# A change to a kernel

A Trainium2 kernel in raw Bass. Each change is traced through the code before it is run; then its result is given, and at the end why.

## The inputs

From the reference program:

~~~python
kernel_name = 'mk_audio_tower_d1_tok_aud1d512_r4_b42581'
~~~

The reference program's inputs, by name, type and shape:

~~~text
x: float32 [32, 120000]
L0_attn_nu: float32 [128]
L0_attn_theta: float32 [128]
L0_attn_gamma_real: float32 [128]
L0_attn_gamma_imag: float32 [128]
L0_ffn_Wr: float32 [128, 8]
L0_ffn_W1: float32 [8, 128, 512]
L0_ffn_b1: float32 [8, 512]
L0_ffn_W2: float32 [8, 512, 128]
L0_ffn_b2: float32 [8, 128]
~~~

## The kernel

This version passes the check below. Parts that the changes do not touch are left out, as marked.

~~~python
from contextlib import ExitStack
import numpy as np
import concourse.bass as bass
from concourse import mybir
ALU = mybir.AluOpType
ACT = mybir.ActivationFunctionType
AX = mybir.AxisListType
F32 = mybir.dt.float32
F16 = mybir.dt.float16
I32 = mybir.dt.int32
U16 = mybir.dt.uint16
P = 128
D = 128
# ... lines 14 to 17 left out
L = 120
# ... lines 19 to 23 left out
E, F, CAP = 8, 512, 1024
FC = F // P
GROUPS = ((0, 32), (32, 64), (64, 128))
# ... lines 27 to 41 left out
WOVEN = 2
# ... lines 43 to 46 left out
LAG = L - 1 + P
# ... lines 48 to 57 left out
def constants():
# ... lines 59 to 61 left out
    basis = (scale * np.cos(np.pi * (2.0 * t + 1.0) * k / (2.0 * D))).astype(np.float32)
# ... lines 63 to 65 left out
    block = np.arange(2 * P).reshape(2, P).T
    base = (block // CHUNKS) * FRAMES + (block % CHUNKS) * L
    unit = np.append(4.0 ** np.arange(ROUNDS - 1, -1, -1), 0.0)
# ... lines 69 to 77 stand in the diff
        "first_of_expert": (p[:, None] == np.arange(E)[None, :]),
        "slot_numbers": p[:, None] + P * np.arange(SLOT_TILES)[None, :],
# ... lines 80 to 84 left out
    table, at = [], {}
    n = 0
    for name, a in parts.items():
        a = np.ascontiguousarray(a, np.float32) if a.dtype != np.float32 else a
        at[name] = (n, n + a.shape[1])
        n += a.shape[1]
        table.append(a)
    return np.concatenate(table, axis=1), at
def half_constants():
# ... lines 94 to 97 left out
    parts = {
# ... lines 99 to 101 left out
        "ones": np.ones((P, P)),
# ... lines 103 to 105 left out
    at, n = {}, 0
    for name, a in parts.items():
        at[name] = (n, n + a.shape[1])
        n += a.shape[1]
    return np.concatenate([a.astype(np.float16) for a in parts.values()], axis=1), at
class Steps:
    def __init__(self, eng):
        self.eng, self.n, self.base = eng, 0, 0
    def one(self):
        self.n += 1
        return 1
    def all(self):
        return self.base + self.n
    def loop(self, start, end, per, peel=False):
        at = self.n
        first = start
        if peel:
            yield start
            assert self.n == at + per, (self.n - at, per)
            first = start + 1
        with self.eng.Fori(first, end) as i:
            self.base, self.n = i * per + (at - start * per), 0
            yield i
            assert self.n == per, (self.n, per)
        self.base, self.n = 0, at + (end - start) * per
# ... lines 131 to 136 left out
def due(value):
    return not isinstance(value, int) or value > 0
def build(nc, x, nu, theta, gamma_r, gamma_i, Wr, W1, b1, W2, b2, out):
    table, at = constants()
    const_dram = nc.inline_tensor(table, name="constants").ap()
# ... lines 142 to 145 left out
    answers = nc.dram_tensor("answers", [2, WEAVES, P * WOVEN], F32).ap()
# ... lines 147 to 152 stand in the diff
            return ctx.enter_context(nc.sbuf_tensor(name, shape, dt))
        const = sb("const", [P, NC1])
        cut = {n: const[:, a:b] for n, (a, b) in at.items()}
        wr_c = sb("wr_c", [P, E])
        mu = sb("mu", [P, 3, 3])
        mu_parts = sb("mu_parts", [P, 4])
# ... lines 159 to 167 left out
        woven = ring_all[:, :, :, :].rearrange("p a b c -> p (a b c)")[:, 0:(LAG + 2 * P) * WOVEN].rearrange(
# ... lines 169 to 175 left out
        wr_place = sb("wr_place", [P, 4, 4, E])
# ... lines 177 to 180 left out
        setup = sb("setup", [P, 6, L + P])
        behind = setup[:, :, :].rearrange("p a b -> p (a b)")[:, 6 * (L + P) - 2 * 20 * HB:]
        pairs_of = behind[:, 0:2 * 9 * HB].rearrange("p (r n) -> p r n", r=2)
        fours_of = behind[:, 2 * 9 * HB:2 * 20 * HB].rearrange("p (r n) -> p r n", r=2)
        par = sb("par", [P, 6])
# ... lines 186 to 189 left out
        w2_ring = sb("w2_ring", [P, 2, FC, D])
# ... lines 191 to 196 stand in the diff
                "xin": [xin_all[:, :, :, :].rearrange("p a b c -> p (a b c)"), 0],
                "setup": [setup[:, :, :].rearrange("p a b -> p (a b)"), 0]}
# ... lines 199 to 223 left out
        half_const = take("setup", half_table.shape[1] // 2).bitcast(F16)
# ... lines 225 to 238 left out
        scores, parts, weight = (take("setup", E * SLOT_TILES).rearrange("p (e m) -> p e m", m=SLOT_TILES)
# ... lines 240 to 249 left out
        banks = ctx.enter_context(nc.psum_tensor("banks", [P, 8, 512], F32))
# ... lines 251 to 253 left out
            return 4 + c % 4
# ... lines 255 to 260 stand in the diff
        rate_ready = sem("rate_ready")
        decay_ready = sem("decay_ready")
        reduced_ready = sem("reduced_ready")
        trig_ready = sem("trig_ready")
        tables_ready = sem("tables_ready")
# ... lines 266 to 268 left out
        wr_sum = sem("wr_sum")
        wr_ready = sem("wr_ready")
        kernel_ready = sem("kernel_ready")
        shift_ready = sem("shift_ready")
        woven_ready = sem("woven_ready")
        powers_ready = sem("powers_ready")
        dve_own = sem("dve_own")
# ... lines 276 to 289 left out
        mu_ready = sem("mu_ready")
        powers_of_mu = sem("powers_of_mu")
# ... lines 292 to 299 left out
        placed = sem("placed")
# ... lines 301 to 357 left out
        R_, ANG, RED, SIN, COS, Q = (setup[:, n, 0:NT] for n in range(6))
        KPAD = setup[:, 0, 0:L - 1 + P]
# ... lines 360 to 366 stand in the diff
                windows = bass.AP(woven.tensor, woven.offset + (SHIFTS - 1 - first) * WOVEN,
                                  [[WOVEN * step, WEAVES], [-WOVEN, PIECE], [1, REACH * WOVEN]])
                sp.dma_start(bass.AP(toeplitz.tensor, first * WEAVES * REACH * WOVEN,
                                     [[REACH * WOVEN, WEAVES], [WEAVES * REACH * WOVEN, PIECE], [1, REACH * WOVEN]]),
                             windows).then_inc(toeplitz_out, 16)
            def state_answers():
                sp.dma_start(bass.AP(answers.tensor, 0, [[P * WOVEN, WEAVES], [WEAVES * P * WOVEN, 2], [1, P * WOVEN]]),
                             bass.AP(woven.tensor, woven.offset + LAG * WOVEN,
                                     [[WOVEN * step, WEAVES], [P * WOVEN, 2], [1, P * WOVEN]])).then_inc(toeplitz_out, 16)
            def weights(e, slot):
                sp.dma_start(w1_ring[:, slot], bass.AP(W1.tensor, e * (D * F) + slot * D * F,
                                                       [[F, D], [1, F]])).then_inc(weights_in[slot], 16)
                sp.dma_start(w2_ring[:, slot], bass.AP(W2.tensor, e * (D * F) + slot * D * F,
                                                       [[D, P], [P * D, FC], [1, D]])).then_inc(weights_in[slot], 16)
            def load_pairs(slot, h, c, pairs=L // 2):
                for q in range(2):
                    sp.dma_start(xin[q * (L // 2):q * (L // 2) + pairs, slot],
                                 frame_pairs(h, c, q, pairs)).then_inc(x_in[slot], 16)
# ... lines 385 to 390 stand in the diff
                        if c == 4:
                            sp.wait_ge(woven_ready, WOVEN + 1)
# ... lines 393 to 396 left out
                else:
                    with sp.Fori(1, CHUNKS // 2 - 1) as cc:
                        for slot in range(2):
                            sp.wait_ge(xt_ready, 8 * cc + (4 * slot + 32 * h - 4))
                            load_pairs(slot, h, 2 * cc + slot)
                sp.wait_ge(xt_ready, 32 * h + 20)
# ... lines 403 to 406 left out
                sp.wait_ge(xt_ready, 32 * h + 24)
# ... lines 408 to 411 left out
                sp.dma_start(xin[last_pair, 1, :, 0:D + TAIL], tail).then_inc(x_in[1], 16)
                sp.dma_start(xin[last_pair, 1, :, D + TAIL:2 * D],
                             zeros_dram.rearrange("(a b) c -> a b c", a=2)).then_inc(x_in[1], 16)
                if h == 0:
                    sp.wait_ge(toeplitz_out, 16 * 7)
                def fill(i, slot, whole=False):
                    if due(8 * i + (2 * slot + 32 * h - 6)):
                        sp.wait_ge(y_ready, 8 * i + (2 * slot + 32 * h - 6))
                    sp.dma_start(ring[L:L + 2, slot].rearrange("p k t -> p (k t)"), bass.AP(
                        answers.tensor, i * (TURN * P) + slot * RING * P,
                        [[D * P, 2], [1, RING * P]])).then_inc(ring_in[slot], 16)
                    for first in range(0, L, SHIFTS):
                        zeros = 0 if whole else first
                        sp.dma_start(lags[first:first + SHIFTS, slot, :, zeros:L, :].rearrange("p g t w -> p g (t w)"), bass.AP(
                            toeplitz.tensor,
                            i * (TURN * REACH) + (slot * RING * REACH + (L - SHIFTS - first + zeros) * WOVEN),
# ... lines 428 to 431 left out
                def move_ends(g):
                    first, end = GROUPS[g]
                    sp.wait_ge(e_copied, 8 * h + end // 16)
                    for ri in range(2):
                        sp.dma_start(e2[first:end, ri, HB:COLS],
                                     ends[ri:97 + ri:32, first // 16:end // 16, :, 0:COLS - HB]).then_inc(e_moved[g], 16)
                def move_states(g):
                    first, end = GROUPS[g]
                    sp.wait_ge(s_ready, 2 * (3 * h + g + 1))
                    for ri in range(2):
                        sp.dma_start(xn[L + ri:L + ri + 1, first:end, :], s2[first:end, ri, :]).then_inc(s_moved[g], 16)
# ... lines 443 to 450 left out
                with sp.Fori(2, D // TURN) as i:
# ... lines 452 to 456 left out
                else:
                    sp.dma_start(b2_all[:, :, :].rearrange("p e d -> p (e d)"),
                                 bass.AP(b2.tensor, 0, [[0, P], [1, E * D]])).then_inc(vectors_in, 16)
                    sp.dma_start(wr_all[:, :, :].rearrange("p d e -> p (d e)"),
                                 bass.AP(Wr.tensor, 0, [[0, P], [1, E * D]])).then_inc(vectors_in, 16)
                    sp.dma_start(b1_rows[:, :], b1.rearrange("e (f p) -> (e f) p", p=P)).then_inc(vectors_in, 16)
                    sp.dma_start(half_const, half_dram).then_inc(vectors_in, 16)
                    for slot in range(2):
                        weights(0, slot)
                sp.wait_ge(y_added, 32 * (h + 1))
                def store_rows(c):
                    rows = LAST if c == CHUNKS - 1 else L
                    sp.dma_start(out_rows(h, c, rows), hid[0:rows, HB * c:HB * (c + 1), :]).then_inc(rows_out[c // 4], 16)
                for c in range(CHUNKS):
                    store_rows(c)
            sp.wait_ge(far_ready, 1)
            for h in range(2):
                sp.dma_start(bass.AP(away_dram.tensor, h * HB * PADDED, [[PADDED, HB], [ROWS * PADDED, E], [1, PADDED]]),
                             far[:, h * PADDED:(h + 1) * PADDED]).then_inc(far_out, 16)
            sp.wait_ge(far_out, 32)
            for part in range(2):
                sp.dma_start(gone[:, part:TB:2, :],
                             bass.AP(away_dram.tensor, part * P * L, [[L, P], [ROWS * PADDED, E], [1, L]])
                             ).then_inc(gone_in, 16)
            with sp.Fori(1, E // 2) as i:
                for slot in range(2):
                    sp.wait_ge(down_ready, i * 4 + (2 * slot - 2))
# ... lines 484 to 501 stand in the diff
                if due(it - 1):
                    act.wait_ge(scales_turned, it - 1)
                act.activation(wide[:, c % 2], small[:, c % 2, 4, :].unsqueeze(2).broadcast_to([L, HB, E]),
                               ACT.Copy).then_inc(wide_ready, 1)
            for h in range(2):
                def copy_xt(n, G):
                    act.wait_ge(xt_ready, G + 1)
                    if due(G - 1):
                        act.wait_ge(h_ready, G - 1)
                    act.activation(xt[:, n % 2], banks[:, n % 2, 0:4 * L].rearrange("p (a b) -> p a b", a=4),
                                   ACT.Copy).then_inc(xt_copied, 1)
                def copy_h(n, slot, G, cc):
                    act.wait_ge(h_ready, G + 1)
# ... lines 515 to 517 left out
                def normalise(c, slot, first, last):
                    if first == DVE_TILES:
                        act.wait_ge(nb_ready, c + (CHUNKS * h + 1))
                    for b in range(first, last):
# ... lines 522 to 527 left out
                def chunk(cc, slot, first=False, last=False):
                    G0 = 8 * cc + (4 * slot + 32 * h)
                    for n in range(4):
                        if not (last and n == 3):
                            copy_xt(n + 1, G0 + (n + 1))
# ... lines 533 to 538 stand in the diff
                    act.wait_ge(l_part, 4 * CHUNKS)
                copy_xt(0, 32 * h)
                if h:
                    act.wait_ge(rows_out[0], 64)
                chunk(0, 0, first=True)
                chunk(0, 1, last=h == 0)
                if h == 0:
                    act.wait_ge(woven_ready, 2)
                    for w in range(1, WOVEN):
                        act.wait_ge(shift_ready, w)
                        act.activation(woven[0:P - w, :, w], banks[0:P - w, 6 + w % 2, 0:LAG + 2 * P],
                                       ACT.Copy).then_inc(woven_ready, 1)
# ... lines 551 to 573 left out
                for c in range(CHUNKS):
                    for n in range(4):
                        G = 4 * c + n + 32 * h
                        act.wait_ge(t2_ready, G + 1)
                        if due(G - 1):
                            act.wait_ge(l_part, G - 1)
# ... lines 580 to 598 left out
            for phase, source in enumerate((upper, lower)):
                for i in turns(act, 0, ROUNDS // 2):
                    for k in range(2):
# ... lines 602 to 604 left out
                        act.wait_ge(sign_ready, 2 * i + (ROUNDS * phase + k + 1))
                        act.activation(counts[:, 2:3], sc[:, 7:8], ACT.Identity, scale=0.5, bias=sc[:, 6:7]
# ... lines 607 to 612 stand in the diff
            act.activation(sc[:, 7:8], sc[:, 7:8], ACT.Gelu)
# ... lines 614 to 644 left out
                    act.activation(parts[:, e:e + 2, :], scores[:, e:e + 2, :], ACT.Exp).then_inc(weight_ready, 2)
# ... lines 646 to 654 stand in the diff
                pe.wait_ge(raw_copied, it + 1)
                pe.transpose(banks[:, logit_bank(c), P:P + L],
                             wide[:, c % 2, :, :].rearrange("p b e -> p (b e)"),
                             cut["identity"][0:L, 0:L]).then_inc(scales_turned, 1)
            for h in range(2):
                def turn(n, G, cc, x1):
# ... lines 661 to 664 left out
                    if due(G - 1):
                        pe.wait_ge(xt_copied, G - 1)
                    spread_rows = banks[:, n % 2, 0:4 * L].rearrange("p (a q j f) -> p a f q j", a=2, q=2, f=2)
                    for i in range(4):
                        a, f = i // 2, i % 2
                        mm = pe.transpose(spread_rows[:, a, f], xin[:, n // 4, 2 * (n % 4) + a, f * D:(f + 1) * D],
# ... lines 671 to 676 stand in the diff
                    if h and n == 2:
                        pe.wait_ge(far_copied, CHUNKS - 2)
                    for i in range(4):
                        mm = pe.matmul(banks[0:L, 2 + n % 4, i * D:(i + 1) * D], xt[:, n % 2, i, :],
                                       cut["basis_t"], start=True, stop=True)
# ... lines 682 to 693 left out
                def shift(w):
                    if w > 2:
                        pe.wait_ge(woven_ready, w)
                    pe.matmul(banks[0:P - w, 6 + w % 2, 0:LAG], cut["identity"][:, w:P], KPAD, start=True, stop=True)
                    pe.matmul(banks[0:P - w, 6 + w % 2, LAG:LAG + 2 * P], cut["identity"][:, w:P],
# ... lines 699 to 704 stand in the diff
                else:
                    eight(0, 160 + 32, last_scales=True)
# ... lines 707 to 712 stand in the diff
                        pe.transpose(banks[0:L, 6 + n, 0:D], src[:, L + 1:NT],
                                     cut["identity"]).then_inc(turned_tables, 1)
# ... lines 715 to 721 left out
                for r in range(8):
                    if r >= 4 or due(8 * h):
                        pe.wait_ge(e_copied, 8 * h + max(r - 3, 0))
                    first, end = next(group for group in GROUPS if 16 * r < group[1])
                    for i in range(4):
                        for j in range(4):
                            k = first + (end - first) // 4 * j + 4 * (r - first // 16) + i
# ... lines 729 to 750 left out
                def turn2(n, c):
# ... lines 752 to 754 left out
                    for j in range(4):
                        mm = pe.transpose(banks[:, n % 2, j * L:(j + 1) * L], hid[:, c * HB + 4 * j + n, :],
                                          cut["identity"][0:L, 0:L])
# ... lines 758 to 768 left out
                pe.wait_ge(placed, 4)
# ... lines 770 to 786 left out
            pe.matmul(banks[:, 1, 0:P], cut["group"], peaks, start=True, stop=True).then_inc(peak_spread, 1)
            pe.wait_ge(vectors_in, 64)
            pe.transpose(banks[:, 2, 0:E * FC], b1_rows[:, :],
                         cut["identity"][0:E * FC, 0:E * FC]).then_inc(b1_turned, 1)
            pe.wait_ge(sum_ready, 1)
            pe.matmul(banks[:, 3, 0:1], cut["group"], sc[:, 4:5], start=True, stop=True).then_inc(sum_spread, 1)
# ... lines 793 to 798 left out
            pe.matmul(banks[:, 5, 0:E], cut["ones"], spread_in[:, 0, :], start=True, stop=True).then_inc(spread_done, 1)
            def offsets(pair):
# ... lines 801 to 807 left out
                pe.matmul(into[:, 8:10], half["ones"], last[:, 1, 0], start=False, stop=True).then_inc(offsets_ready, 1)
# ... lines 809 to 830 left out
            def ffn_turn(n):
                if n < 2 * E:
# ... lines 833 to 835 left out
                    for m in range(4):
                        mm = pe.transpose(banks[:, 0, m * P:(m + 1) * P], normed[:, n // 2 % 2, 4 * (n % 2) + m, :],
                                          cut["identity"])
# ... lines 839 to 861 left out
            for pair in range(PAIRS):
                offsets(pair)
                if pair == 0:
                    pe.wait_ge(spread_in_ready, 2)
                    pe.matmul(banks[:, 5, 2 * E:4 * E], cut["ones"],
# ... lines 867 to 887 left out
            down(2 * E - 1)
# ... lines 889 to 909 stand in the diff
                dve.tensor_scalar(Q, ANG, float(1 / TWO_PI), quarter, ALU.mult, ALU.add).then_inc(dve_own, own.one())
                dve.wait_ge(dve_own, own.all())
                dve.tensor_scalar(Q, Q, MAGIC, -MAGIC, ALU.add, ALU.add).then_inc(dve_own, own.one())
                src = ANG
                for part in (C1, C2, C3):
                    dve.wait_ge(dve_own, own.all())
                    dve.scalar_tensor_tensor(dst, Q, -part, src, ALU.mult, ALU.add).then_inc(dve_own, own.one())
                    src = dst
                if n:
                    dve.wait_ge(dve_own, own.all())
# ... lines 920 to 953 stand in the diff
                                       hid[:, bass.ds(c * HB + b, 1), :].rearrange("p a k -> p (a k)"))
                if n == 3:
                    ins.then_inc(dve_own, own.one())
            def moments(slots, ready, with_mean):
# ... lines 958 to 960 left out
                dve.tensor_tensor(diff, mean0, mean1, ALU.subtract).then_inc(dve_own, own.one())
                dve.scalar_tensor_tensor(total, sq0, D * EPS, sq1, ALU.add, ALU.add).then_inc(dve_own, own.one())
                if with_mean:
                    dve.tensor_tensor(mean_sum, mean0, mean1, ALU.add).then_inc(dve_own, own.one())
# ... lines 965 to 968 left out
                dve.tensor_tensor(var, diff, total, ALU.add).then_inc(ready, slots.stop - slots.start)
            def scaled(h, c):
                it = c + CHUNKS * h
                dve.wait_ge(scales_turned, it + 1)
# ... lines 973 to 978 stand in the diff
                        ins = dve.tensor_scalar(xn[0:L, :, bass.ds(c * HB + b, 1)].rearrange("p k a -> p (k a)"),
                                                hid[:, bass.ds(c * HB + b, 1), :].rearrange("p a k -> p (a k)"),
                                                small[:, slot, 4, b:b + 1], small[:, slot, 6, b:b + 1],
                                                ALU.mult, ALU.add)
# ... lines 983 to 987 left out
                def front(cc, slot, first=False, last=False):
                    c = 2 * cc + slot
                    it = c + CHUNKS * h
                    for n in range(4):
                        dve.wait_ge(h_copied, 4 * it + (n + 1))
                        halves_stats(c, slot, n)
                        if n == 1 and not first:
                            bias(c - 1, 1 - slot)
                        if n == 1 and first and h:
                            scaled(0, CHUNKS - 1)
                        if n == 1 and not first:
# ... lines 999 to 1005 left out
                    if not (first or last):
                        dve.wait_ge(nb_ready, c + CHUNKS * h)
                        normalise(c - 1, 1 - slot)
# ... lines 1009 to 1015 stand in the diff
                front(CHUNKS // 2 - 1, 0)
                front(CHUNKS // 2 - 1, 1, last=True)
                bias(CHUNKS - 1, 1)
                def doubled(part, level, far_back, near, dst, done, count):
                    dve.scalar_tensor_tensor(dst, far_back, mu[part, level, 0:1], near,
                                             ALU.mult, ALU.add).then_inc(dve_own, own.one())
                    dve.wait_ge(dve_own, own.all())
                    for ri in range(2):
                        m = (2, 1)[ri]
                        dve.scalar_tensor_tensor(dst[:, ri], far_back[:, 1 - ri], mu[part, level, m:m + 1], dst[:, ri],
                                                 ALU.mult, ALU.add).then_inc(done, count())
# ... lines 1027 to 1041 left out
                def add_products(i):
                    for n in range(8):
                        dve.wait_ge(y_ready, 8 * i + (n + 32 * h + 1))
                        rows = hid[:, :, bass.ds(i * TURN + 4 * n, 4)]
                        dve.tensor_tensor(rows, rows, banks[0:L, 2 + n % 4, :].rearrange("p (k n) -> p n k", k=4),
                                          ALU.add).then_inc(y_added, 1)
                if h == 0:
                    dve.wait_ge(powers_of_mu, 10)
                    dve.wait_ge(woven_ready, WOVEN + 1)
# ... lines 1051 to 1065 left out
                def rows_moments(first, end):
                    if due(end - 2 + CHUNKS * h):
                        dve.wait_ge(rstd2_ready, end - 2 + CHUNKS * h)
                    moments(slice(first % 2, first % 2 + end - first), var2_ready, False)
# ... lines 1070 to 1094 left out
            dve.tensor_tensor(sc[:, 0:1], sc[:, 0:1], sc[:, 8:9], ALU.max).then_inc(dve_own, own.one())
            dve.wait_ge(dve_own, own.all())
# ... lines 1097 to 1102 stand in the diff
            dve.wait_ge(dve_own, own.all())
            dve.tensor_reduce(sc[:, 1:2], peaks_of_expert, AX.X, ALU.max).then_inc(dve_own, own.one())
            dve.wait_ge(dve_own, own.all())
            dve.tensor_scalar(far, far, -1.0, sc[:, 1:2], ALU.mult, ALU.add).then_inc(far_ready, 1)
# ... lines 1107 to 1109 left out
            for phase, source in enumerate((upper, lower)):
                for i in own.loop(0, ROUNDS // 2, 8):
                    for k in range(2):
# ... lines 1113 to 1117 left out
                        dve.scalar_tensor_tensor(marks[1], source, trial[:, k, 1:2], marks[0], ALU.is_lt, ALU.add,
                                                 accum_out=sc[:, 12:13]).then_inc(dve_own, own.one())
                        dve.wait_ge(dve_own, own.all())
                        dve.tensor_scalar(sc[:, 13:14], sc[:, 12:13], PACK_ROUND, -PACK_ROUND,
                                          ALU.add, ALU.add).then_inc(dve_own, own.one())
                        dve.wait_ge(dve_own, own.all())
                        dve.tensor_scalar(counts[:, 0:1], sc[:, 13:14], 1.0 / PACK, None, ALU.mult)
                        dve.tensor_tensor(counts[:, 1:2], sc[:, 12:13], sc[:, 13:14], ALU.subtract
                                          ).then_inc(count_ready, 1)
                        dve.wait_ge(count_spread, turn - phase)
                        dve.scalar_tensor_tensor(passed[:, :], banks[:, 4, 0:3], wanted_below,
                                                 cut["units"][:, bass.ds(i * 6 + 3 * k, 3)], ALU.is_lt, ALU.mult,
                                                 accum_out=delta).then_inc(dve_own, own.one())
                        dve.wait_ge(dve_own, own.all())
                        dve.tensor_scalar(trial[:, 1 - k, :], cut["trials"][:, bass.ds(i * 8 + 4 * (k + 1), 4)],
                                          trial[:, k, 3:4], delta, ALU.add, ALU.add).then_inc(trials_ready, 1)
                dve.wait_ge(trials_ready, (ROUNDS + 1) * (phase + 1))
                dve.tensor_copy(sc[:, 15:16].bitcast(U16)[:, 1 - phase:2 - phase], prefix).then_inc(dve_own, own.one())
                if phase == 0:
# ... lines 1137 to 1141 left out
                    dve.tensor_copy(trial[:, 0, :], cut["trials"][:, 0:4]).then_inc(dve_own, own.one())
# ... lines 1143 to 1147 left out
            dve.tensor_scalar(spread_in[:, 0, :], cut["first_of_expert"], sc[:, 15:16], None, ALU.mult
# ... lines 1149 to 1156 left out
            def extract(pair):
# ... lines 1158 to 1165 left out
                dve.tensor_tensor_scan(flat(numbered[:, pair]), keep[:, :, :].rearrange("p a b -> p (a b)"),
                                       flat(marked_off[:, pair]), 0.0, ALU.mult, ALU.add).then_inc(totals_ready, 1)
# ... lines 1168 to 1191 left out
                for c in range(4):
                    room, start = (bounds[:, n, 4 * pair + c:4 * pair + c + 1] for n in range(2))
                    dve.tensor_scalar(numbered[:, pair, 1, c], numbered[:, pair, 1, c], room, start,
                                      ALU.min, ALU.add).then_inc(dve_own, own.one())
# ... lines 1196 to 1204 left out
            def choose(e):
                for q in range(2):
# ... lines 1207 to 1214 left out
                    dve.tensor_reduce(place[:, 0, :], marked[:, :, :], AX.X, ALU.add).then_inc(dve_own, own.one())
                    dve.scalar_tensor_tensor(place[:, 1, :], base2[:, :, 0], float(P), base2[:, :, 1],
                                             ALU.mult, ALU.add).then_inc(dve_own, own.one())
                    dve.wait_ge(dve_own, own.all())
                    dve.tensor_tensor(index[:, e * SLOT_TILES + 4 * q:e * SLOT_TILES + 4 * q + 4], place[:, 0, :],
                                      place[:, 1, :], ALU.add).then_inc(index_ready, 1)
            def prepare(e):
# ... lines 1222 to 1232 left out
                dve.tensor_tensor(diff, mean0, mean1, ALU.subtract).then_inc(dve_own, own.one())
                dve.tensor_tensor(total, sq0, sq1, ALU.add).then_inc(dve_own, own.one())
                dve.tensor_tensor(mean_sum, mean0, mean1, ALU.add).then_inc(dve_own, own.one())
# ... lines 1236 to 1239 left out
                dve.scalar_tensor_tensor(total, diff, D / 4.0, total, ALU.mult, ALU.add).then_inc(dve_own, own.one())
                dve.wait_ge(dve_own, own.all())
                dve.tensor_scalar(diff, total, 1.0 / D, EPS, ALU.mult, ALU.add).then_inc(dve_own, own.one())
# ... lines 1243 to 1246 left out
                for _ in range(3):
# ... lines 1248 to 1252 left out
                    dve.scalar_tensor_tensor(rstd, square, 1.5, rstd, ALU.add, ALU.mult).then_inc(dve_own, own.one())
                dve.wait_ge(dve_own, own.all())
                dve.scalar_tensor_tensor(shift, mean, -1.0, rstd, ALU.mult, ALU.mult).then_inc(rstd3_ready, 1)
                for m in range(SLOT_TILES):
                    ins = dve.scalar_tensor_tensor(adds[:, e * SLOT_TILES + m, :], found[:, e * SLOT_TILES + m, :],
                                                   mean[:, m:m + 1], wr_all[:, :, e], ALU.subtract, ALU.mult,
# ... lines 1259 to 1263 left out
                dve.tensor_tensor(score, score, spread[:, 0, e:e + 1].broadcast_to([P, SLOT_TILES]),
                                  ALU.subtract).then_inc(score_ready, 1)
            def collect(e):
                for g in range(2):
                    dve.wait_ge(down_ready, 2 * e + g + 1)
                    dve.tensor_tensor(adds[:, e * SLOT_TILES + 4 * g:e * SLOT_TILES + 4 * g + 4, :],
                                      banks[:, 5 + g, :].rearrange("p (m d) -> p m d", m=4),
                                      b2_all[:, e:e + 1, :].broadcast_to([P, 4, D]), ALU.add).then_inc(down_copied, 1)
            def weigh(e, g):
                if g == 0:
                    dve.wait_ge(weight_ready, e + 1)
                    dve.tensor_tensor(weight[:, e, :], parts[:, e, :],
                                      spread[:, 1, e:e + 1].broadcast_to([P, SLOT_TILES]), ALU.mult).then_inc(dve_own, own.one())
# ... lines 1277 to 1279 left out
                dve.tensor_tensor(dst, dst, weight[:, e, 4 * g:4 * g + 4].unsqueeze(2).broadcast_to([P, 4, D]),
# ... lines 1281 to 1308 left out
        @block.gpsimd
# ... lines 1310 to 1329 stand in the diff
                        it = 2 * cc + (slot + CHUNKS * h)
# ... lines 1331 to 1335 left out
                        scale, shift = (small[:, slot, n, ACT_END:HB].unsqueeze(2).broadcast_to([L, HB - ACT_END, D])
# ... lines 1337 to 1339 left out
                        pool.wait_ge(rows_scaled, it + 1)
# ... lines 1341 to 1346 stand in the diff
                    pool.memset(keep[:, :, :], 1.0).then_inc(keep_ready, 1)
# ... lines 1348 to 1364 left out
            def add(e):
                if e:
                    pool.wait_ge(added, 128 * e)
                for m in range(SLOT_TILES):
# ... lines 1369 to 1371 left out
                    pool.indirect_dma_start(rows, bass.IndirectOffsetOnAxis(ap=index[:, n:n + 1], axis=0),
                                            adds[:, n, :], None, compute_op=ALU.add, oob_is_err=True,
# ... lines 1374 to 1378 left out
            for e in range(E):
                add(e)
# ... lines 1381 to 1402 left out
~~~

## The check

Each version is built for the chip and then run in the instruction-level simulator with its race detector on. The run must end, and the outputs must be finite and agree with the reference within bounds. A version can fail by a data race, a semaphore race, a deadlock, NaN or inf, wrong values, a read of memory that it has not written, or a refusal by the build. The simulator fills memory that was never written with NaN and refuses most reads of bytes that still belong to an earlier tile.

## Change 1, to the kernel above

~~~diff
--- before.py
+++ after.py
@@ -69,9 +69,9 @@
     trials = (unit[:, None] * np.array([1, 2, 3, 0]) - np.array([0, 0, 0.5, 0])).reshape(-1)
     units = np.repeat(unit, 3)
     parts = {
-        "basis_t": basis.T,
         "identity": np.eye(P),
         "times": np.tile(times, (P, 1)),
+        "basis_t": basis.T,
         "ones": np.ones((P, P)),
         "group": group,
         "other_group": (group - 1) * 3e38,
@@ -147,6 +147,7 @@
     kept = nc.dram_tensor("kept", [ROWS * FRAMES, D], F32).ap()
     away_dram = nc.dram_tensor("away", [E, ROWS * PADDED], F32).ap()
     NC1 = table.shape[1]
+    EYE, EARLY = at["identity"][1], at["basis_t"][1]
     NT = 2 * L + 1
     with ExitStack() as ctx:
         def sb(name, shape, dt=F32):
@@ -191,6 +192,7 @@
         b2_all = sb("b2_all", [P, E, D])
         wr_all = sb("wr_all", [P, D, E])
         b1_rows = sb("b1_rows", [E * FC, P])
+        par_rows = b1_rows[0:4, :]
         b1_cols = sb("b1_cols", [P, E * FC])
         free = {"hid": [hid_all[:, :, :].rearrange("p a b -> p (a b)"), 0],
                 "xn": [xn_all[:, :, :].rearrange("p a b -> p (a b)"), 0],
@@ -255,6 +257,11 @@
         def sem(name):
             return ctx.enter_context(nc.semaphore(name))
         const_in = sem("const_in")
+        early_in = sem("early_in")
+        banks_zeroed = sem("banks_zeroed")
+        rest_in = sem("rest_in")
+        params_turned = sem("params_turned")
+        params_ready = sem("params_ready")
         params_in = sem("params_in")
         wr_in = sem("wr_in")
         a_ready = sem("a_ready")
@@ -360,7 +367,7 @@
         block = ctx.enter_context(nc.Block())
         @block.sync
         def _(sp):
-            sp.dma_start(const[:, :], const_dram[:, 0:NC1]).then_inc(const_in, 16)
+            sp.dma_start(const[:, 0:EYE], const_dram[:, 0:EYE]).then_inc(const_in, 16)
             step = ring_all[:, 0, 0, :].ap[0][0]
             def shifted_kernels(piece):
                 first = piece * PIECE
@@ -385,6 +392,9 @@
             for h in range(2):
                 if h == 0:
                     for c in range(CHUNKS - 2):
+                        if c == 2:
+                            sp.dma_start(const[:, EARLY:NC1], const_dram[:, EARLY:NC1]).then_inc(rest_in, 16)
+                            sp.dma_start(wr_c[:, :], Wr).then_inc(wr_in, 16)
                         if c >= 2:
                             sp.wait_ge(xt_ready, 4 * c - 4)
                         load_pairs(c % 2, h, c)
@@ -484,18 +494,17 @@
                     weights(i * 2, slot)
         @block.scalar
         def _(act):
+            act.dma_start(const[:, EYE:EARLY], const_dram[:, EYE:EARLY]).then_inc(early_in, 16)
             for n, v in enumerate((nu, theta, gamma_r, gamma_i)):
-                act.dma_start(par[:, n:n + 1], v.rearrange("(p a) -> p a", a=1)).then_inc(params_in, 16)
-            act.dma_start(wr_c[:, :], Wr).then_inc(wr_in, 16)
-            act.wait_ge(params_in, 64)
+                act.dma_start(par_rows[n:n + 1, :], v.rearrange("(a p) -> a p", a=1)).then_inc(params_in, 16)
+            act.wait_ge(params_ready, 1)
             act.activation(par[:, 4:5], par[:, 0:1], ACT.Exp).then_inc(a_ready, 1)
-            act.wait_ge(const_in, 16)
+            act.wait_ge(early_in, 16)
             act.wait_ge(rate_ready, 1)
             act.activation(R_, cut["times"], ACT.Exp, scale=par[:, 5:6]).then_inc(decay_ready, 1)
-            act.wait_ge(reduced_ready, 1)
-            act.activation(SIN, RED, ACT.Sin).then_inc(trig_ready, 1)
-            act.wait_ge(reduced_ready, 2)
-            act.activation(COS, ANG, ACT.Sin).then_inc(trig_ready, 1)
+            def sine(n):
+                act.wait_ge(reduced_ready, n + 1)
+                act.activation((SIN, COS)[n], (RED, ANG)[n], ACT.Sin).then_inc(trig_ready, 1)
             def widen(h, c):
                 it = c + CHUNKS * h
                 act.wait_ge(rstd2_ready, it + 1)
@@ -533,6 +542,8 @@
                         copy_h(n, slot, G0 + n, cc)
                         if h and first and n == 0:
                             widen(0, CHUNKS - 1)
+                        if h == 0 and first and n < 2:
+                            sine(n)
                         if n >= 2 and not first:
                             normalise(2 * cc + (slot - 1), 1 - slot, *((DVE_TILES, ACT_MID), (ACT_MID, ACT_END))[n - 2])
                 if h:
@@ -607,6 +618,7 @@
                                        ).then_inc(count_act, 1)
                 if phase == 0:
                     act.activation(lower, words[:, :, 0:1].rearrange("p n a -> p (n a)"), ACT.Copy).then_inc(lower_ready, 1)
+            act.wait_ge(rest_in, 16)
             for n, name in enumerate(("base_high", "base_low")):
                 act.activation(rank[:, :, L + n:L + n + 1].rearrange("p (e h) a -> p h (e a)", h=2),
                                cut[name].unsqueeze(2).broadcast_to([P, 2, E]), ACT.Copy).then_inc(base_ready, 1)
@@ -646,9 +658,9 @@
         @block.tensor
         def _(pe):
             pe.wait_ge(const_in, 16)
-            pe.wait_ge(wr_in, 16)
-            pe.matmul(banks[:, 2, 0:E], cut["ones"], wr_c[:, :], start=True, stop=True).then_inc(wr_sum, 1)
-            pe.wait_ge(wr_ready, 1)
+            pe.wait_ge(banks_zeroed, 2)
+            pe.wait_ge(params_in, 64)
+            pe.transpose(banks[:, 2, 0:4], par_rows, cut["identity"][0:4, 0:4]).then_inc(params_turned, 1)
             def turn_scales(h, c):
                 it = c + CHUNKS * h
                 pe.wait_ge(wide_ready, it + 1)
@@ -671,6 +683,9 @@
                                           cut["identity"][0:L, 0:L].rearrange("p (q j) -> p q j", q=2))
                     mm.then_inc(xt_ready, 1)
                 def dct(n, G):
+                    if h == 0 and isinstance(G, int) and G == 0:
+                        pe.wait_ge(early_in, 16)
+                        pe.wait_ge(params_ready, 1)
                     pe.wait_ge(xt_copied, G + 1)
                     if due(G - 3):
                         pe.wait_ge(h_copied, G - 3)
@@ -699,6 +714,9 @@
                               setup[:, 3:5, 1:P + 1], start=True, stop=True).then_inc(shift_ready, 1)
                 if h == 0:
                     eight(0, 32)
+                    pe.wait_ge(wr_in, 16)
+                    pe.wait_ge(rest_in, 16)
+                    pe.matmul(banks[:, 6, 0:E], cut["ones"], wr_c[:, :], start=True, stop=True).then_inc(wr_sum, 1)
                     pe.wait_ge(kernel_ready, 4)
                     for w in range(1, WOVEN):
                         shift(w)
@@ -707,6 +725,7 @@
                 for cc in turns(pe, 1, CHUNKS // 2 - 1):
                     eight(cc, 32 * cc + (160 * h + 32))
                 if h == 0:
+                    pe.wait_ge(wr_ready, 1)
                     pe.wait_ge(tables_ready, 2)
                     pe.wait_ge(woven_ready, WOVEN + 1)
                     for n, src in enumerate((ANG, RED)):
@@ -889,21 +908,16 @@
         @block.vector
         def _(dve):
             own = Steps(dve)
-            dve.memset(banks[0:98, 6:8, :], 0.0)
-            dve.memset(banks[0:98, 0:2, :], 0.0)
+            dve.memset(banks[0:98, 0:2, :], 0.0).then_inc(banks_zeroed, 1)
+            dve.memset(banks[0:98, 6:8, :], 0.0).then_inc(banks_zeroed, 1)
             dve.memset(s2[:, :, 0:HB], 0.0)
             dve.memset(e2[:, :, 0:HB], 0.0)
-            dve.wait_ge(wr_sum, 1)
-            dve.scalar_tensor_tensor(wr_c[:, :], banks[:, 2, 0:E], -1.0 / D, wr_c[:, :],
-                                     ALU.mult, ALU.add).then_inc(wr_ready, 1)
-            dve.memset(wr_place[:, :, :, :], 0.0).then_inc(wr_ready, 1)
-            dve.wait_ge(wr_ready, 2)
-            for n in range(4):
-                dve.tensor_copy(wr_place[:, n, n, :], wr_c[:, :]).then_inc(placed, 1)
-            dve.wait_ge(params_in, 64)
+            dve.wait_ge(params_turned, 1)
+            dve.tensor_copy(par[:, 0:4], banks[:, 2, 0:4]).then_inc(params_ready, 1)
+            dve.wait_ge(params_ready, 1)
             dve.wait_ge(a_ready, 1)
             dve.tensor_scalar(par[:, 5:6], par[:, 4:5], -1.0, None, ALU.mult).then_inc(rate_ready, 1)
-            dve.wait_ge(const_in, 16)
+            dve.wait_ge(early_in, 16)
             dve.tensor_scalar(ANG, cut["times"], par[:, 1:2], None, ALU.mult).then_inc(dve_own, own.one())
             for n, (dst, quarter) in enumerate(((RED, 0.0), (ANG, 0.25))):
                 dve.wait_ge(dve_own, own.all())
@@ -920,34 +934,6 @@
                     dve.tensor_scalar(dst, dst, float(np.pi / 2), None, ALU.add).then_inc(dve_own, own.one())
                 dve.wait_ge(dve_own, own.all())
                 dve.tensor_scalar(dst, dst, PI_IN, -PI_IN, ALU.min, ALU.max).then_inc(reduced_ready, 1)
-            dve.wait_ge(decay_ready, 1)
-            dve.wait_ge(trig_ready, 2)
-            dve.tensor_tensor(ANG, COS, R_, ALU.mult).then_inc(tables_ready, 1)
-            dve.tensor_tensor(RED, SIN, R_, ALU.mult).then_inc(tables_ready, 1)
-            dve.wait_ge(tables_ready, 2)
-            dve.tensor_copy(mu[:, 0, 0:1], ANG[:, L:L + 1]).then_inc(mu_ready, 1)
-            dve.tensor_copy(mu[:, 0, 1:2], RED[:, L:L + 1]).then_inc(mu_ready, 1)
-            dve.tensor_scalar(mu[:, 0, 2:3], RED[:, L:L + 1], -1.0, None, ALU.mult).then_inc(mu_ready, 1)
-            N1 = L + 1
-            dve.tensor_scalar(Q[:, 0:N1], RED[:, 0:N1], par[:, 3:4], None, ALU.mult).then_inc(dve_own, own.one())
-            dve.memset(KPAD[:, 0:L - 1], 0.0).then_inc(dve_own, own.one())
-            dve.memset(KPAD[:, 2 * L - 1:], 0.0)
-            dve.memset(setup[:, 3:5, L + 1:P + 1], 0.0).then_inc(kernel_ready, 1)
-            dve.wait_ge(dve_own, own.all())
-            dve.scalar_tensor_tensor(SIN[:, 0:N1], ANG[:, 0:N1], par[:, 2:3], Q[:, 0:N1],
-                                     ALU.mult, ALU.subtract).then_inc(kernel_ready, 1)
-            dve.wait_ge(kernel_ready, 2)
-            dve.tensor_scalar(Q[:, 0:N1], ANG[:, 0:N1], par[:, 3:4], None, ALU.mult).then_inc(dve_own, own.one())
-            dve.tensor_copy(KPAD[:, L - 1:2 * L - 1], SIN[:, 0:L]).then_inc(kernel_ready, 1)
-            dve.wait_ge(dve_own, own.all())
-            dve.scalar_tensor_tensor(COS[:, 0:N1], RED[:, 0:N1], par[:, 2:3], Q[:, 0:N1],
-                                     ALU.mult, ALU.add).then_inc(dve_own, own.one())
-            dve.wait_ge(dve_own, own.all())
-            dve.tensor_scalar(COS[:, 0:N1], COS[:, 0:N1], -1.0, None, ALU.mult).then_inc(kernel_ready, 1)
-            dve.wait_ge(kernel_ready, 4)
-            dve.tensor_copy(woven[:, 0:LAG, 0], KPAD).then_inc(woven_ready, 1)
-            dve.tensor_copy(woven[:, LAG:LAG + 2 * P, 0].rearrange("p (a b) -> p a b", a=2),
-                            setup[:, 3:5, 1:P + 1]).then_inc(woven_ready, 1)
             def halves_stats(c, slot, n):
                 for b in range(4 * n, 4 * n + 4):
                     ins = dve.bn_stats(stats[:, slot, b, :],
@@ -973,6 +959,43 @@
                 dve.wait_ge(raw_copied, it + 1)
                 part = far[:, c * L + h * PADDED:(c + 1) * L + h * PADDED]
                 dve.tensor_tensor(part, part, banks[:, logit_bank(c), P:P + L], ALU.mult).then_inc(far_copied, 1)
+            def kernel_tables():
+                dve.wait_ge(decay_ready, 1)
+                dve.wait_ge(trig_ready, 2)
+                dve.tensor_tensor(ANG, COS, R_, ALU.mult).then_inc(tables_ready, 1)
+                dve.tensor_tensor(RED, SIN, R_, ALU.mult).then_inc(tables_ready, 1)
+                dve.wait_ge(tables_ready, 2)
+                dve.tensor_copy(mu[:, 0, 0:1], ANG[:, L:L + 1]).then_inc(mu_ready, 1)
+                dve.tensor_copy(mu[:, 0, 1:2], RED[:, L:L + 1]).then_inc(mu_ready, 1)
+                dve.tensor_scalar(mu[:, 0, 2:3], RED[:, L:L + 1], -1.0, None, ALU.mult).then_inc(mu_ready, 1)
+                N1 = L + 1
+                dve.tensor_scalar(Q[:, 0:N1], RED[:, 0:N1], par[:, 3:4], None, ALU.mult).then_inc(dve_own, own.one())
+                dve.memset(KPAD[:, 0:L - 1], 0.0).then_inc(dve_own, own.one())
+                dve.memset(KPAD[:, 2 * L - 1:], 0.0)
+                dve.memset(setup[:, 3:5, L + 1:P + 1], 0.0).then_inc(kernel_ready, 1)
+                dve.wait_ge(dve_own, own.all())
+                dve.scalar_tensor_tensor(SIN[:, 0:N1], ANG[:, 0:N1], par[:, 2:3], Q[:, 0:N1],
+                                         ALU.mult, ALU.subtract).then_inc(kernel_ready, 1)
+                dve.wait_ge(kernel_ready, 2)
+                dve.tensor_scalar(Q[:, 0:N1], ANG[:, 0:N1], par[:, 3:4], None, ALU.mult).then_inc(dve_own, own.one())
+                dve.tensor_copy(KPAD[:, L - 1:2 * L - 1], SIN[:, 0:L]).then_inc(kernel_ready, 1)
+                dve.wait_ge(dve_own, own.all())
+                dve.scalar_tensor_tensor(COS[:, 0:N1], RED[:, 0:N1], par[:, 2:3], Q[:, 0:N1],
+                                         ALU.mult, ALU.add).then_inc(dve_own, own.one())
+                dve.wait_ge(dve_own, own.all())
+                dve.tensor_scalar(COS[:, 0:N1], COS[:, 0:N1], -1.0, None, ALU.mult).then_inc(kernel_ready, 1)
+                dve.wait_ge(kernel_ready, 4)
+                dve.tensor_copy(woven[:, 0:LAG, 0], KPAD).then_inc(woven_ready, 1)
+                dve.tensor_copy(woven[:, LAG:LAG + 2 * P, 0].rearrange("p (a b) -> p a b", a=2),
+                                setup[:, 3:5, 1:P + 1]).then_inc(woven_ready, 1)
+            def router_weights():
+                dve.wait_ge(wr_sum, 1)
+                dve.scalar_tensor_tensor(wr_c[:, :], banks[:, 6, 0:E], -1.0 / D, wr_c[:, :],
+                                         ALU.mult, ALU.add).then_inc(wr_ready, 1)
+                dve.memset(wr_place[:, :, :, :], 0.0).then_inc(wr_ready, 1)
+                dve.wait_ge(wr_ready, 2)
+                for n in range(4):
+                    dve.tensor_copy(wr_place[:, n, n, :], wr_c[:, :]).then_inc(placed, 1)
             for h in range(2):
                 def normalise(c, slot):
                     for b in range(DVE_TILES):
@@ -1009,7 +1032,11 @@
                 if due(32 * h):
                     dve.wait_ge(y_ready, 32 * h)
                 front(0, 0, first=True)
+                if h == 0:
+                    kernel_tables()
                 front(0, 1)
+                if h == 0:
+                    router_weights()
                 for cc in own.loop(1, CHUNKS // 2 - 1, 12):
                     front(cc, 0)
                     front(cc, 1)
@@ -1097,6 +1124,7 @@
             dve.tensor_scalar(peaks, cut["identity"], sc[:, 0:1], None, ALU.mult).then_inc(peak_ready, 1)
             dve.memset(sc[:, 6:7], SEG / 2.0).then_inc(dve_own, own.one())
             dve.memset(wanted_below, CAP - 0.5).then_inc(dve_own, own.one())
+            dve.wait_ge(rest_in, 16)
             dve.tensor_copy(trial[:, 0, :], cut["trials"][:, 0:4]).then_inc(dve_own, own.one())
             dve.wait_ge(peak_spread, 1)
             dve.tensor_tensor(peaks_of_expert, banks[:, 1, 0:P], cut["other_group"], ALU.add).then_inc(dve_own, own.one())
@@ -1310,20 +1338,6 @@
         def _(pool):
             pool.memset(powers[:, :], -0.5).then_inc(powers_ready, 1)
             pool.wait_ge(powers_ready, 1)
-            pool.wait_ge(mu_ready, 3)
-            for level in range(2):
-                if level:
-                    pool.wait_ge(powers_of_mu, 5)
-                real = mu[:, level, 0:1]
-                pool.tensor_tensor(mu_parts[:, 0:2], mu[:, level, 0:2], mu[:, level, 0:2],
-                                   ALU.mult).then_inc(powers_of_mu, 1)
-                pool.tensor_tensor(mu_parts[:, 2:4], mu[:, level, 1:3], real.broadcast_to([P, 2]),
-                                   ALU.mult).then_inc(powers_of_mu, 1)
-                pool.wait_ge(powers_of_mu, 5 * level + 2)
-                pool.tensor_tensor(mu[:, level + 1, 0:1], mu_parts[:, 0:1], mu_parts[:, 1:2],
-                                   ALU.subtract).then_inc(powers_of_mu, 1)
-                pool.tensor_tensor(mu[:, level + 1, 1:3], mu_parts[:, 2:4], mu_parts[:, 2:4],
-                                   ALU.add).then_inc(powers_of_mu, 2)
             for h in range(2):
                 for cc in turns(pool, 0, CHUNKS // 2):
                     for slot in range(2):
@@ -1341,6 +1355,21 @@
                         pool.wait_ge(nb_ready, it + 1)
                         pool.tensor_tensor(xn[0:L, :, last_tiles].rearrange("p k b -> p b k"),
                                            scaled_rows[:, :, :], shift, ALU.add).then_inc(xn_pool, 1)
+                if h == 0:
+                    pool.wait_ge(mu_ready, 3)
+                    for level in range(2):
+                        if level:
+                            pool.wait_ge(powers_of_mu, 5)
+                        real = mu[:, level, 0:1]
+                        pool.tensor_tensor(mu_parts[:, 0:2], mu[:, level, 0:2], mu[:, level, 0:2],
+                                           ALU.mult).then_inc(powers_of_mu, 1)
+                        pool.tensor_tensor(mu_parts[:, 2:4], mu[:, level, 1:3], real.broadcast_to([P, 2]),
+                                           ALU.mult).then_inc(powers_of_mu, 1)
+                        pool.wait_ge(powers_of_mu, 5 * level + 2)
+                        pool.tensor_tensor(mu[:, level + 1, 0:1], mu_parts[:, 0:1], mu_parts[:, 1:2],
+                                           ALU.subtract).then_inc(powers_of_mu, 1)
+                        pool.tensor_tensor(mu[:, level + 1, 1:3], mu_parts[:, 2:4], mu_parts[:, 2:4],
+                                           ALU.add).then_inc(powers_of_mu, 2)
                 if h:
                     for group in range(3):
                         pool.wait_ge(e_moved[group], 32 * 2)
~~~

### Trace

1. Inventory.
- The table order becomes identity, times, basis_t, rest. `EYE` is 128 and `EARLY` is the end of basis_t.
- `par_rows` aliases `b1_rows[0:4]`, and five semaphores are added.
- SP loads columns 0:EYE on `const_in`. At c == 2 it loads the rest on `rest_in` and `wr_c` on `wr_in`.
- ACT loads EYE:EARLY on `early_in` and four parameter rows. `sine(n)` moves into the first chunk, and a `rest_in` wait is added.
- PE transposes the parameters into bank 2, and dct gets waits. The router sum moves to bank 6, with a later `wr_ready` wait.
- DVE signals its memsets and copies the parameters. `kernel_tables` follows front(0,0), and `router_weights` follows front(0,1). A `rest_in` wait is added.
- Pool's mu powers move behind the h = 0 chunk loop.

2. Are all constants landed before use? The three DMAs cover [0,EYE), [EYE,EARLY) and [EARLY,NC1), disjoint and complete.
- PE waits `const_in` first, which covers identity.
- `cut["times"]` follows `early_in` on ACT and on DVE. The basis follows `early_in` in dct. "ones" follows `rest_in` on PE, and that also covers the later "group".
- DVE waits `rest_in` before `trials`, `other_group` and the later units.
- ACT waits `rest_in` before `base_high`.

3. DVE lost its `const_in` wait yet later reads `cut["identity"]` for `peaks`. PE waited `const_in`, then incremented `params_turned` from the transpose, and DVE waits that. The order is transitive. Some other constant readers sit in omitted lines; whatever comes from DVE after `router_weights` already follows `wr_sum`, hence `rest_in`.

4. Parameters. Four DMAs of [1,128] each reach partitions 0 to 3, giving `params_in` 64. PE waits 64, then transposes [4,128] with a 4x4 identity into [128,4] of bank 2. Start partitions are 0 and the dtype is fp32, so the shape is legal. DVE copies PSUM to `par[:, 0:4]` after `params_turned`. `params_ready` is waited by DVE itself and by ACT before the Exp. `par[:, 4:5]` and `par[:, 5:6]` are outside the copy.

5. Could the bank 2 read meet dct 0, which writes `banks[0:L, 2 + n % 4]`? The wait on `params_ready` stands under `h == 0 and isinstance(G, int) and G == 0`. ACT's count is `8 * cc + 4 * slot + 32 * h`, so the first dct of `eight(0, 32)` would carry the Python int 0. The argument 32 is the x_in threshold, two DMAs of 16 per chunk. The body of `eight` is omitted, but xt_copied counting `G + 1` supports this numbering. Later dcts are in order behind it.

6. `par_rows` against `b1_rows`. The b1 DMA comes from SP far later, after waits on `xt_ready`, whose increments follow the parameter transpose on PE. PE matmuls complete in program order by the Trainium skill's TensorE page. Both the old DMA write and the old read are ordered before the new DMA.

7. Zeroed banks. PE waits `banks_zeroed` 2, the total of the two memsets, before any write to banks 0, 1, 6 or 7. DVE is FIFO, and both increments are needed.

8. Router sum in bank 6, columns 0:8. Before it come turns in banks 0 and 1 and dcts in banks 2 to 5. After it, `shift(1)` uses `6 + 1 % 2` = bank 7, and WOVEN = 2 gives only w = 1. Columns LAG + 2P = 247 + 256 = 503, inside one bank. ACT reads bank 7 while DVE reads bank 6, so there is no collision. The next bank 6 writer is the table transpose at n = 0, which follows `pe.wait_ge(wr_ready, 1)`. The first DVE increment is on the instruction that reads bank 6; the following memset's comes later on the same FIFO. The read is closed off.

9. `wr_c`: the DMA signals `wr_in` 16, PE waits it, `wr_sum` 1 orders DVE's rewrite after both the DMA and the matmul's read. The copies to `wr_place` follow `wr_ready` 2. PE's logits follow `placed` 4.

10. Deadlock at start. The DVE memsets wait for nothing. PE needs SP and ACT DMAs issued without waits. DVE gets `params_turned`, ACT gets `params_ready`, then `a_ready`, `rate_ready` and both `reduced_ready` increments precede DVE's front. ACT runs copy_xt(0), chunk(0,0), `sine(0)` at n = 0 and `sine(1)` at n = 1. Their waits 1 and 2 are met by DVE work that precedes front. DVE front(0,0) needs h_copied 1 to 4, which ACT supplies. Then `trig_ready` 2 and `decay_ready` 1 hold for `kernel_tables`.

11. Does ACT need DVE work held behind `kernel_tables`? With `first=True`, chunk(0,0) has no normalise. In chunk(0,1), normalise at n = 2 waits `nb_ready` 1, and bias(0) comes at n = 1 of front(0,1), before `router_weights`. `kernel_tables` depends only on chunk(0,0), so no cycle forms.

12. DVE stops at `wr_sum` until PE ends `eight(0,32)`. That needs ACT's copies of chunk 1. SP issues the rest and `wr_c` at c == 2, before `xt_ready` 4, then loads chunk 2. SP blocks at c == 4 on `woven_ready` 3: two from DVE's `kernel_tables`, one from ACT after shift 1. PE reaches the shift with chunks 0 to 3 loadable. ACT waits `woven_ready` 2 and `shift_ready` 1 after chunk(0,1), both available.

13. Middle trips. `own.loop(1, 3, 12)` with CHUNKS = 8 starts from a Python count that includes the moved `own.one()` calls, made outside the loop. The assertion of 12 per trip is untouched, because both helpers run before it under h == 0. The waits inside `kernel_tables` use `own.all()`, which now also counts front(0,0)'s increments; all were issued earlier.

14. Setup hazards. `ANG = COS * R_` overwrites ANG after `trig_ready` 2, so ACT's read is finished; RED likewise. KPAD overwrites R_ after the own wait or the in-order `tables_ready` 2. The moved sequence keeps every wait. Setup was already in use during later chunks, as PE's `src[:, L + 1:NT]` transpose shows.

15. Pool. The mu powers give 1+1+1+2 per level, 10 in total. DVE waits 10 only after the h = 0 chunk loops. Pool's chunk loop needs only per-chunk signals, so DVE finishes its fronts without Pool's mu work. `mu_ready` 3 arrives from `kernel_tables`. Internal waits 2, 5 and 7 are unchanged.

16. Weighing. The riskiest access is the bank 2 parameter copy against the first dct, closed by `pe.wait_ge(params_ready, 1)` if the first call carries int 0, which the counts support. Next is bank 6, closed by the moved `wr_ready` wait. No fault was met on the printed lines, so a pass is forecast, with some doubt left for the omitted constant readers.

Verdict before the run: it passes the check (chance of passing: 83 in 100).

### Result

The version passed the check. It also gave the right result on a Trainium2 chip.

## Why change 1 passed

A near version failed with a data race:

~~~text
PsumBankConflict: PSUM bank conflict (core 0): PE WRITE(banks) and the earlier DVE WRITE(banks) both use PSUM bank 0, partitions 0-31, and nothing orders them: the earlier instruction is DVE instruction #2 and engine PE is only synchronized with DVE instructions through #0.
Prior Instruction I-4667 : DVE Memset out=[dt.float32@banks_set:[[4096, 98], [1, 1024]]] mode=Const constant=0 
Current Instruction I-1944 :  PE Matmult wait:S[x_in0]>=32 out=[dt.float32@banks_set:[[4096, 128], [2, 120]]] in=[dt.float32@const_set:[[964, 120], [1, 120]], dt.float32@xin_set:[[4096, 120], [1, 128]]] start_tensor_calc=True stop_tensor_calc=True is_transpose=True tile_size=(128, 128) tile_position=(0, 0) 
~~~

From that version to this one:

~~~diff
--- before.py
+++ after.py
@@ -259,4 +259,5 @@
         const_in = sem("const_in")
         early_in = sem("early_in")
+        banks_zeroed = sem("banks_zeroed")
         rest_in = sem("rest_in")
         params_turned = sem("params_turned")
@@ -658,4 +659,5 @@
         def _(pe):
             pe.wait_ge(const_in, 16)
+            pe.wait_ge(banks_zeroed, 2)
             pe.wait_ge(params_in, 64)
             pe.transpose(banks[:, 2, 0:4], par_rows, cut["identity"][0:4, 0:4]).then_inc(params_turned, 1)
@@ -907,6 +909,6 @@
         def _(dve):
             own = Steps(dve)
-            dve.memset(banks[0:98, 6:8, :], 0.0)
-            dve.memset(banks[0:98, 0:2, :], 0.0)
+            dve.memset(banks[0:98, 0:2, :], 0.0).then_inc(banks_zeroed, 1)
+            dve.memset(banks[0:98, 6:8, :], 0.0).then_inc(banks_zeroed, 1)
             dve.memset(s2[:, :, 0:HB], 0.0)
             dve.memset(e2[:, :, 0:HB], 0.0)
~~~

The easiest place to break is the start of PE's queue. In the passing kernel PE waited `pe.wait_ge(wr_ready, 1)` before its first turn. DVE made that increment after both bank memsets in its in-order queue, so the router sum also protected the zeroing of banks 0, 1, 6 and 7.

The change moves that wait to just before the table transposes. Apart from `banks_zeroed`, what now opens PE's queue is `const_in`, `params_in` and a transpose into bank 2, and none of these comes from DVE. `params_turned` runs from PE to DVE, so it orders nothing for PE.

The near version lacks `banks_zeroed` and has the two bank memsets in the other order. That order alone gives PE nothing to wait on. Its message names a DVE Memset, "DVE instruction #2", and a PE transpose of `xin` into bank 0. It says PE is synchronized with DVE "only" through #0. The memset of `banks[0:98, 0:2, :]` stood second there.

Here both memsets carry `.then_inc(banks_zeroed, 1)`, and `pe.wait_ge(banks_zeroed, 2)` needs both to have completed. The ordering rule comes from the message. The PSUM page agrees that two engines must not touch one bank and quadrant at once.

The moved router sum in bank 6 is closed by `wr_ready` before the next table transpose there. Bank 2 is closed by the `params_ready` wait in `dct`.

The trace in hindsight. The forecast was right. Step 7 decided it: two increments, a wait for 2, before PE writes banks 0, 1, 6 or 7. Step 16 ranked the bank 2 copy as riskiest, while the near run failed at bank 0.

Step 14 holds through the second half of its "or": `dve.memset(KPAD[:, 0:L - 1], 0.0)` stands before the own wait, and `dve.wait_ge(tables_ready, 2)` orders it after the reads of `R_`.

Step 5 rested on the left-out body of `eight` for the int 0. Steps 2 and 3 left unseen constant readers open. The simulator pass shows no fault in these places for this build, and the chip run separately gave the right result.

To carry over. When a change moves a cross-engine wait later, list every earlier instruction of the signalling engine that the wait also covered, here the PSUM memsets ahead of `wr_ready`, and find the new wait that covers each before the other engine's first write to those banks.
